# Placement of the third LayerNorm's Scalar-engine quads around the last attention batch

A Trainium2 kernel in raw Bass, reviewed for correctness before it was run.

## The reference

~~~python
import numpy as np
import jax
import jax.numpy as jnp
def _softmax(x, axis=-1):
    return jax.nn.softmax(x, axis=axis)
def _gelu(x):
    return jax.nn.gelu(x, approximate=True)
def _silu(x):
    return jax.nn.silu(x)
def _sigmoid(x):
    return jax.nn.sigmoid(x)
def _layernorm(x, axis=-1, eps=1e-05):
    m = jnp.mean(x, axis=axis, keepdims=True)
    v = jnp.var(x, axis=axis, keepdims=True)
    return (x - m) / jnp.sqrt(v + eps)
def _scatter_add(tgt, idx, src, axis=0):
    return tgt.at[idx].add(src)
def _segment_sum(src, seg, n):
    return jax.ops.segment_sum(src, seg, n)
kernel_name = 'mk_macaron_d1_jaxref_r8_bac1ad'
def setup_inputs(seed: int=0):
    np.random.seed(seed)
    _w = jnp.asarray
    def _L0_attn_setup():
        import jax, jax.numpy as jnp
        import numpy as np
        N_HEADS = 16
        EPS = 1e-06
        key = jax.random.key(seed)
        ks = jax.random.split(key, 10)
        B, T, D = (2, 256, 128)
        x = jax.random.normal(ks[0], (B, T, D), dtype=jnp.float32)
        norm_w = jnp.ones((D,), dtype=jnp.float32)
        bound = float(np.sqrt(6.0 / (D + D)))
        def lin(k):
            return jax.random.uniform(k, (D, D), dtype=jnp.float32, minval=-bound, maxval=bound)
        Wq, Wk, Wv, Wo = (lin(ks[1]), lin(ks[2]), lin(ks[3]), lin(ks[4]))
        bq = jnp.zeros((D,), dtype=jnp.float32)
        bk = jnp.zeros((D,), dtype=jnp.float32)
        bv = jnp.zeros((D,), dtype=jnp.float32)
        bo = jnp.zeros((D,), dtype=jnp.float32)
        return {'x': x, 'norm_w': norm_w, 'Wq': Wq, 'bq': bq, 'Wk': Wk, 'bk': bk, 'Wv': Wv, 'bv': bv, 'Wo': Wo, 'bo': bo}
    _L0_attn_in = _L0_attn_setup()
    def _L0_ffn_setup():
        import jax, jax.numpy as jnp
        import numpy as np
        D_MODEL = 128
        MLP_DIM = 512
        N_EXPERTS = 8
        B, T = (4, 128)
        key = jax.random.key(seed)
        ks = jax.random.split(key, 7)
        scale_in = (1.0 / D_MODEL) ** 0.5
        scale_out = (1.0 / MLP_DIM) ** 0.5
        bound_g = (1.0 / D_MODEL) ** 0.5
        w_gate = jax.random.uniform(ks[0], (D_MODEL, N_EXPERTS), minval=-bound_g, maxval=bound_g, dtype=jnp.float32)
        b_gate = jax.random.uniform(ks[1], (N_EXPERTS,), minval=-bound_g, maxval=bound_g, dtype=jnp.float32)
        W1 = jax.random.uniform(ks[2], (N_EXPERTS, D_MODEL, MLP_DIM), minval=-scale_in, maxval=scale_in, dtype=jnp.float32)
        b1 = jnp.zeros((N_EXPERTS, MLP_DIM), dtype=jnp.float32)
        W2 = jax.random.uniform(ks[3], (N_EXPERTS, MLP_DIM, D_MODEL), minval=-scale_out, maxval=scale_out, dtype=jnp.float32)
        b2 = jnp.zeros((N_EXPERTS, D_MODEL), dtype=jnp.float32)
        x = jax.random.normal(ks[4], (B, T, D_MODEL), dtype=jnp.float32)
        return {'x': x, 'w_gate': w_gate, 'b_gate': b_gate, 'W1': W1, 'b1': b1, 'W2': W2, 'b2': b2}
    _L0_ffn_in = _L0_ffn_setup()
    _d = {'L0_attn_x': _L0_attn_in['x'], 'L0_attn_norm_w': _L0_attn_in['norm_w'], 'L0_attn_Wq': _L0_attn_in['Wq'], 'L0_attn_bq': _L0_attn_in['bq'], 'L0_attn_Wk': _L0_attn_in['Wk'], 'L0_attn_bk': _L0_attn_in['bk'], 'L0_attn_Wv': _L0_attn_in['Wv'], 'L0_attn_bv': _L0_attn_in['bv'], 'L0_attn_Wo': _L0_attn_in['Wo'], 'L0_attn_bo': _L0_attn_in['bo'], 'L0_ffn_w_gate': _L0_ffn_in['w_gate'], 'L0_ffn_b_gate': _L0_ffn_in['b_gate'], 'L0_ffn_W1': _L0_ffn_in['W1'], 'L0_ffn_b1': _L0_ffn_in['b1'], 'L0_ffn_W2': _L0_ffn_in['W2'], 'L0_ffn_b2': _L0_ffn_in['b2']}
    _x0 = _d['L0_attn_x']
    _d['L0_attn_x'] = jax.random.normal(jax.random.fold_in(jax.random.key(seed), 1), (8, 256, 128), dtype=_x0.dtype)
    del _x0
    return _d
def reference(L0_attn_x, L0_attn_norm_w, L0_attn_Wq, L0_attn_bq, L0_attn_Wk, L0_attn_bk, L0_attn_Wv, L0_attn_bv, L0_attn_Wo, L0_attn_bo, L0_ffn_w_gate, L0_ffn_b_gate, L0_ffn_W1, L0_ffn_b1, L0_ffn_W2, L0_ffn_b2):
    def _L0_attn_ref(x, norm_w, Wq, bq, Wk, bk, Wv, bv, Wo, bo):
        import jax, jax.numpy as jnp
        import numpy as np
        N_HEADS = 16
        EPS = 1e-06
        B, T, D = x.shape
        H = N_HEADS
        hd = D // H
        xn = x * jax.lax.rsqrt(jnp.mean(x * x, axis=-1, keepdims=True) + EPS) * norm_w
        q = (xn @ Wq.T + bq).reshape(B, T, H, hd).transpose(0, 2, 1, 3)
        k = (xn @ Wk.T + bk).reshape(B, T, H, hd).transpose(0, 2, 1, 3)
        v = (xn @ Wv.T + bv).reshape(B, T, H, hd).transpose(0, 2, 1, 3)
        scale = 1.0 / jnp.sqrt(jnp.asarray(hd, dtype=x.dtype))
        scores = jnp.einsum('bhqd,bhkd->bhqk', q, k) * scale
        causal = jnp.triu(jnp.ones((T, T), dtype=bool), k=1)
        scores = jnp.where(causal, jnp.asarray(-jnp.inf, dtype=scores.dtype), scores)
        attn = jax.nn.softmax(scores, axis=-1)
        out = jnp.einsum('bhqk,bhkd->bhqd', attn, v)
        out = out.transpose(0, 2, 1, 3).reshape(B, T, D)
        out = out @ Wo.T + bo
        return xn + out
    def _L0_ffn_ref(x, w_gate, b_gate, W1, b1, W2, b2):
        import jax, jax.numpy as jnp
        import numpy as np
        D_MODEL = 128
        MLP_DIM = 512
        N_EXPERTS = 8
        B, T = (4, 128)
        b, t, d = x.shape
        x_flat = x.reshape(b * t, d)
        logits = x_flat @ w_gate + b_gate
        probs = jax.nn.softmax(logits, axis=-1)
        route_p = jnp.max(probs, axis=-1)
        route_idx = jnp.argmax(probs, axis=-1)
        h = jnp.einsum('nd,edm->enm', x_flat, W1) + b1[:, None, :]
        h = jax.nn.relu(h)
        y = jnp.einsum('enm,emd->end', h, W2) + b2[:, None, :]
        n = b * t
        out = y[route_idx, jnp.arange(n)] * route_p[:, None]
        return out.reshape(b, t, d)
    x = L0_attn_x
    x = x + 0.5 * _L0_ffn_ref(_layernorm(x, axis=-1), L0_ffn_w_gate, L0_ffn_b_gate, L0_ffn_W1, L0_ffn_b1, L0_ffn_W2, L0_ffn_b2)
    x = x + _L0_attn_ref(_layernorm(x, axis=-1), L0_attn_norm_w, L0_attn_Wq, L0_attn_bq, L0_attn_Wk, L0_attn_bk, L0_attn_Wv, L0_attn_bv, L0_attn_Wo, L0_attn_bo)
    x = x + 0.5 * _L0_ffn_ref(_layernorm(x, axis=-1), L0_ffn_w_gate, L0_ffn_b_gate, L0_ffn_W1, L0_ffn_b1, L0_ffn_W2, L0_ffn_b2)
    return x
_drawn_inputs = setup_inputs
def setup_inputs(seed=0):
    import zlib
    import numpy as np
    out = dict(_drawn_inputs(seed))
    spreads = {'L0_attn_norm_w': (1.0, 0.2),
     'L0_attn_bq': (0.0, 0.8),
     'L0_attn_bk': (0.0, 0.8),
     'L0_attn_bv': (0.0, 0.1),
     'L0_attn_bo': (0.0, 0.1),
     'L0_ffn_b1': (0.0, 0.8),
     'L0_ffn_b2': (0.0, 0.424)}
    factors = {'L0_ffn_b_gate': 6.653}
    for name, (base, spread) in spreads.items():
        noise = np.random.default_rng([zlib.crc32(name.encode()), seed]).standard_normal(out[name].shape)
        drawn = base * np.exp(spread * noise) if base else spread * noise
        out[name] = jnp.asarray(drawn.astype(out[name].dtype))
    for name, factor in factors.items():
        out[name] = (out[name] * factor).astype(out[name].dtype)
    return out
~~~

## The kernel before

This version deadlocked:

~~~text
DeadlockException: Deadlock detected!
simulate(): machine quiescent with 29 timeline(s) still parked — deadlock:
  core 0 I-1662: parked on SemWait { wait: SyncWait { sync_type: semaphore, id: 129, ant_name: Some("ln_bias2"), wait_mode: sem_ge_imm, wait_value: Some(3), wait_reg: None }, receive_overhead_ns: 8 }
  core 0 I-1663: parked on DeviceAcquire { device: Engine { engine: Activation, component: WAIT_STAGE }, role: OTHER, parts: DeviceParts { mask: 65535, mode: 0 } }
  core 0 I-1665: parked on DeviceAcquire { device: Engine { engine: Activation, component: WAIT_STAGE }, role: OTHER, parts: DeviceParts { mask: 65535, mode: 0 } }
  core 0 I-2645: parked on SemWait { wait: SyncWait { sync_type: semaphore, id: 247, ant_name: Some("attn_projected"), wait_mode: sem_ge_imm, wait_value: Some(7), wait_reg: None }, receive_overhead_ns: 7 }
  core 0 I-2647: parked on DeviceAcquire { device: Engine { engine: DVE, component: WAIT_STAGE }, role: OTHER, parts: DeviceParts { mask: 65535, mode: 0 } }
  core 0 I-2648: parked on DeviceAcquire { device: Engine { engine: DVE, component: WAIT_STAGE }, role: OTHER, parts: DeviceParts { mask: 65535, mode: 0 } }
  core 0 I-2649: parked on DeviceAcquire { device: Engine { engine: DVE, component: WAIT_STAGE }, role: OTHER, parts: DeviceParts { mask: 65535, mode: 0 } }
  core 0 I-2651: parked on DeviceAcquire { device: Engine { engine: DVE, component: WAIT_STAGE }, role: OTHER, parts: DeviceParts { mask: 65535, mode: 0 } }
[cut]
~~~

Parts that the change does not touch are left out, as marked.

~~~python
from contextlib import ExitStack
import numpy as np
import concourse.bass as bass
from concourse import mybir
F32 = mybir.dt.float32
BF16 = mybir.dt.bfloat16
I32 = mybir.dt.int32
U32 = mybir.dt.uint32
ALU = mybir.AluOpType
ACT = mybir.ActivationFunctionType
AX = mybir.AxisListType
P = 128
D = 128
B, T = 8, 256
NT = B * T // P
NQ = NT // 4
NE, HID = 8, 512
HC = HID // P
NS = NT + NE - 1
WCOLS = HID + HC + D
ECOLS = WCOLS + HC * D
SPL = 3
AHEAD = 5
NOTOK = NT * P
NH, HD = 16, 8
NPAIR = NH // 2
BLK = 6
JROWS = BLK * HD
SROWS = 2 * JROWS
MROW = SROWS
KROWS = MROW + 3
LN_EPS, RMS_EPS = 1e-5, 1e-6
NEG = -1e30
SCALE = 1.0 / float(np.sqrt(np.float32(HD)))
C_ID, C_UP, C_MS, C_ONE, C_J, C_REV, C_T = 0, 128, 256, 384, 512, 528, 536
C_MHALF = C_T + NS
C_PLACE = C_MHALF + 4
C_TOK = C_PLACE + P
C_LANE = C_TOK + NT
C_SELF = C_LANE + 1
C_END = C_SELF + NS
# ... lines 42 to 57 left out
def build(nc, x_in, wqkvo, cols_in, rows_in, w_gate, experts_in, const_in, out):
    ctx = ExitStack()
    with ctx:
        def sb(name, shape, dt=F32):
            return ctx.enter_context(nc.sbuf_tensor(name, shape, dt))
        def sem(name):
            return ctx.enter_context(nc.semaphore(name))
        def sems(name, n):
            return [sem(f"{name}{i}") for i in range(n)]
        bank = [ctx.enter_context(nc.psum_tensor(f"bank{i}", [P, 512], F32)) for i in range(8)]
# ... lines 68 to 148 left out
        xn_d = nc.dram_tensor("xn_d", [NOTOK + 1, D], F32, kind="Internal").ap()
        y_d = nc.dram_tensor("y_d", [NOTOK + NS * P, D], F32, kind="Internal").ap()
        sp_d = nc.dram_tensor("sp_d", [B * 2 * BLK * P, T], BF16, kind="Internal").ap()
# ... lines 152 to 231 left out
        MM_BANK = dict(skip_group_check=True)
# ... lines 233 to 347 left out
                def scatter(t):
                    pool.wait_ge(e_yc[f], t + 1)
                    pool.indirect_dma_start(y_d[:, :], bass.IndirectOffsetOnAxis(ap=tok_s[:, t:t + 1], axis=0),
                                            ys_sb[:, t % 4, :], None).then_inc(e_st[f][t % 4], 16)
                pool.wait_ge(xn_st[f], 16 * NQ)
                if f == 0:
                    pool.wait_ge(notok_s, 16)
                pool.wait_ge(r_tok[f], 2)
                for t in range(AHEAD):
                    gather(t)
                for t in range(NS):
                    if t + AHEAD < NS:
                        gather(t + AHEAD)
                    scatter(t)
            pool.wait_ge(cst_s, 16)
            for q in range(NQ):
                ln_scale(0, q)
            for k in range(2):
                pool.memset(qz[k][:, :, :, :, :].rearrange("p h j i n -> p (h j i n)").bitcast(F32), 0.0
                            ).then_inc(static_s, 1)
                pool.memset(ks[k][:, :, :], -1.0).then_inc(static_s, 1)
            pool.memset(va[:, :, :, :, :], 0.0).then_inc(static_s, 1)
            pool.wait_ge(static_s, 5)
            pool.memset(va[:, :, :, :, HD:HD + 1], 1.0).then_inc(static_s, 1)
            hot_tiles(0)
            expert_tiles(0)
            def residual(q):
                tiles = slice(4 * q, 4 * q + 4)
                bc = lambda row: row.unsqueeze(1).broadcast_to((P, 4, D))
                pool.wait_ge(ln_xn[1], q + 1)
                pool.wait_ge(ln_xa[1], q + 1)
                if q > 0:
                    pool.wait_ge(q_res, 3 * q)
                pool.tensor_tensor(res[:, :, :], xn[:, tiles, :], bc(norm_w), ALU.mult).then_inc(q_res, 1)
                pool.wait_ge(q_res, 3 * q + 1)
                pool.tensor_tensor(res[:, :, :], res[:, :, :], bc(bo), ALU.add).then_inc(q_res, 1)
                pool.wait_ge(q_res, 3 * q + 2)
                pool.tensor_tensor(x[:, tiles, :], x[:, tiles, :], res[:, :, :], ALU.add).then_inc(q_res, 1)
            ln_scale(1, 0)
            for q in range(1, NQ):
                ln_scale(1, q)
                residual(q - 1)
            residual(NQ - 1)
            def max_split(b, half):
                n = 2 * b + half
                pool.wait_ge(a_mx, 6 * n + 6)
                need(pool, a_mt, n - 1)
                z_ = zero[:, 0:16].rearrange("p (q h) -> p q h", q=2)
                m_, r_, s_ = mh[:, half, :, :, :].rearrange("p q j h -> p q (j h)"), mr[:, half, :, :], mb[:, half, :, :, :]
                pool.tensor_tensor(s_[:, :, 0, :], m_, z_, ALU.add).then_inc(a_mch, 1)
                pool.wait_ge(a_mch, 4 * n + 1)
                pool.tensor_tensor(r_, m_, s_[:, :, 0, :], ALU.subtract).then_inc(a_mch, 1)
                pool.wait_ge(a_mch, 4 * n + 2)
                pool.tensor_tensor(s_[:, :, 1, :], r_, z_, ALU.add).then_inc(a_mch, 1)
                pool.wait_ge(a_mch, 4 * n + 3)
                pool.tensor_tensor(r_, r_, s_[:, :, 1, :], ALU.subtract).then_inc(a_mch, 1)
                pool.wait_ge(a_mch, 4 * n + 4)
                pool.tensor_tensor(s_[:, :, 2, :], r_, z_, ALU.add).then_inc(a_mb, 1)
            def mask(b, half, pp, late):
                pool.wait_ge(a_e, 12 * b + 6 * half + 3 * pp + 2 + late)
                n = 2 * pp + late
                need(pool, a_pm, 8 * b + 4 * half + n - 3)
                pool.tensor_tensor(turn[:, n:n + 1], zero[:, 0:1], zero[:, 0:1], ALU.add)
                if late:
                    p_ = pT[:, 3 * pp + 2, :].rearrange("p (h n) -> p h n", h=4)
                else:
                    p_ = pT[:, 3 * pp:3 * pp + 2, :].rearrange("p u (j n) -> p (u j) n", j=2)[:, :, 0:P]
                pool.affine_select(out=p_, in_=p_, pattern=[[0, 4], [1, P]], compare_op=ALU.is_ge, fill=0.0,
                                   base=0, channel_multiplier=-1).then_inc(a_pm, 1)
            def step(b, half, more=True):
                if half == 0:
                    max_split(b, 1)
                elif more:
                    max_split(b + 1, 0)
                for n in range(4):
                    mask(b, half, n // 2, n % 2)
                    if not more and half == 0 and n < NQ - 1:
                        ln_scale(2, n)
            max_split(0, 0)
            for half in range(2):
                step(0, half)
            with pool.Fori(0, 3) as i:
                for k in range(2):
                    for half in range(2):
                        step(2 * i + 1 + k, half)
            for half in range(2):
                step(7, half, more=False)
            ln_scale(2, NQ - 1)
            hot_tiles(1)
            expert_tiles(1)
        @block.scalar
        def _(act):
            def ln_apply(n, q):
                act.wait_ge(ln_nb[n], q + 1)
                for t in range(4 * q + 2, 4 * q + 4):
                    i1 = act.activation(xn[:, t, :], x[:, t, :], ACT.Identity, bias=nb[:, t:t + 1],
                                        scale=rs[:, t:t + 1])
                i1.then_inc(ln_xa[n], 1)
            def gate_copy(f, q):
                act.wait_ge(g_T[f], q + 1)
                if q >= 2:
                    act.wait_ge(g_lg[f], q - 1)
                act.copy(gT[:, q % 2, :], bank[q % 2][:, :]).then_inc(g_Tc[f], 1)
            def route_exp(f):
                act.wait_ge(r_sh[f], 1)
                act.activation(ex[:, :, :], sh[:, :, :], ACT.Exp).then_inc(r_ex[f], 1)
            def expert_tiles(f):
                def copy_T(t, par):
                    act.wait_ge(e_T[f], t + 1)
                    need(act, e_h[f], t - 1)
                    act.copy(xsT[:, par, :], bank[par][:, 0:P]).then_inc(e_Tc[f], 1)
                def relu(t, par, k):
                    act.wait_ge(e_h[f], t + 1)
                    need(act, e_y[f], t - 1)
                    for c in range(2):
                        mm = act.activation(hT[:, par, c, :], bank[2 + 2 * par][:, c * P:(c + 1) * P], ACT.Relu,
                                            bias=ew[:, k, HID + c:HID + c + 1])
                    mm.then_inc(e_ha[f], 1)
                def step(t, k, do_T=True, do_h=True):
                    if do_T:
                        copy_T(t + 2, k % 2)
                    if do_h:
                        relu(t + 1, (k + 1) % 2, (k + 1) % 4)
                copy_T(0, 0)
                copy_T(1, 1)
                relu(0, 0, 0)
                for k in range(4):
                    step(k, k)
                with act.Fori(1, NS // 4) as i:
                    for k in range(4):
                        step(4 * i + k, k)
                for t in range(NS // 4 * 4, NS):
                    step(t, t % 4, do_T=t + 2 < NS, do_h=t + 1 < NS)
            for q in range(NQ):
                ln_apply(0, q)
                if q > 0:
                    gate_copy(0, q - 1)
            gate_copy(0, NQ - 1)
            route_exp(0)
            expert_tiles(0)
            act.wait_ge(attw_s, 32)
            def quad_copy(q):
                act.wait_ge(q_T, q + 1)
                need(act, q_v, q - 1)
                act.copy(xnT[:, q % 2, :], bank[q % 2][:, :]).then_inc(q_Tc, 1)
            def quad_split1(q):
                act.wait_ge(q_qk, q + 1)
                if q >= SPL:
                    act.wait_ge(q_std[q - SPL], 128)
                for t in range(2):
                    mm = act.activation(spl[:, q % SPL, 0, t, :], bank[2 + 2 * (q % 2) + t][:, :], ACT.Identity,
                                        bias=cols[:, t:t + 1])
                mm.then_inc(q_s1, 1)
            def quad_split2(q):
                act.wait_ge(q_r, q + 1)
                act.copy(spl[:, q % SPL, 1, :, :], qkr[:, q % 2, :, :]).then_inc(q_s2, 1)
            for q in range(NQ):
                ln_apply(1, q)
                quad_copy(q)
                if q > 0:
                    quad_split2(q - 1)
                quad_split1(q)
            quad_split2(NQ - 1)
            def exp_unit(b, half, u):
                n = 12 * b + 6 * half + u
                act.wait_ge(a_st, n + 1)
                need(act, a_pv, 4 * (2 * b + half - 1) + (1, 1, 2, 3, 3, 4)[u]
                     if not isinstance(b, int) or 2 * b + half > 0 else 0)
                act.activation(pT[:, u, :], bank[2 + u % 2][:, :], ACT.Exp, scale=SCALE
                               ).then_inc(a_e, 1)
            def max_copy(b, half):
                act.wait_ge(a_mt, 2 * b + half + 1)
                need(act, a_m[half], 16 * b)
                act.copy(mT[:, half, :], bank[6][0:24, 0:P].bitcast(BF16)).then_inc(a_mtc, 1)
            def out_copy(b, half):
                act.wait_ge(a_pv, 4 * (2 * b + half) + 4)
                need(act, a_oT, 2 * b)
                act.copy(oT[half][:, :, :], bank[4 + half][:, :].rearrange("p (g n) -> p g n", g=2)
                         ).then_inc(a_ot, 1)
            def step(b, half, more, first=False):
                for u in range(6):
                    exp_unit(b, half, u)
                    if u == 2:
                        if half == 0:
                            max_copy(b, 1)
                        elif more:
                            max_copy(b + 1, 0)
                    if u == 3 and not (first and half == 0):
                        out_copy(b if half else b - 1, 1 - half)
                    if u == 3 and half == 1 and not first:
                        act.wait_ge(a_aT, b)
                        act.copy(anT[:, :], bank[7][:, 0:T]).then_inc(a_aTc, 1)
            max_copy(0, 0)
            for half in range(2):
                step(0, half, True, first=True)
            with act.Fori(0, 3) as i:
                for k in range(2):
                    for half in range(2):
                        step(2 * i + 1 + k, half, True)
            step(7, 0, False)
            for q in range(NQ - 1):
                ln_apply(2, q)
            step(7, 1, False)
            out_copy(7, 1)
            gate_copy(1, 0)
            gate_copy(1, 1)
            act.wait_ge(a_aT, B)
            act.copy(anT[:, :], bank[7][:, 0:T]).then_inc(a_aTc, 1)
            gate_copy(1, 2)
            ln_apply(2, 3)
            gate_copy(1, 3)
            route_exp(1)
            expert_tiles(1)
        @block.vector
        def _(dve):
            def ln_stats(n, q):
                if n == 0:
                    dve.wait_ge(x_in_s[q], 16)
                elif n == 1:
                    dve.wait_ge(comb[0], q + 1)
                for t in range(4 * q, 4 * q + 4):
                    i1 = dve.bn_stats(st6[:, t, :], x[:, t, :])
                i1.then_inc(ln_st[n], 1)
                dve.wait_ge(ln_st[n], q + 1)
                for t in range(4 * q, 4 * q + 4):
                    i1 = dve.bn_aggr(mv[:, t, :], st6[:, t, :])
                i1.then_inc(ln_mv[n], 1)
            def ln_apply(n, q):
                dve.wait_ge(ln_rs[n], q + 1)
                dve.scalar_tensor_tensor(nb[:, 4 * q:4 * q + 4], mv[:, 4 * q:4 * q + 4, 0], -1.0,
                                         rs[:, 4 * q:4 * q + 4], ALU.mult, ALU.mult).then_inc(ln_nb[n], 1)
                for t in range(4 * q, 4 * q + 2):
                    i1 = dve.tensor_scalar(xn[:, t, :], x[:, t, :], mv[:, t, 0:1], rs[:, t:t + 1],
                                           ALU.subtract, ALU.mult)
                i1.then_inc(ln_xn[n], 1)
            def layernorm(n):
                ln_stats(n, 0)
                for q in range(1, NQ):
                    ln_stats(n, q)
                    ln_apply(n, q - 1)
                ln_apply(n, NQ - 1)
            def route(f):
                for q in range(NQ):
                    dve.wait_ge(g_lg[f], q + 1)
                    i1 = dve.tensor_tensor(lg[:, 4 * q:4 * q + 4, :],
                                           bank[2 + q][:, 0:4 * NE].rearrange("p (t e) -> p t e", t=4),
                                           b_gate.unsqueeze(1).broadcast_to((P, 4, NE)), ALU.add)
                n = [0]
                def chain(ins):
                    n[0] += 1
                    ins.then_inc(r_ch[f], 1)
                    dve.wait_ge(r_ch[f], n[0])
                chain(i1)
                chain(dve.tensor_reduce(mx[:, :], lg[:, :, :], AX.X, ALU.max))
                mxb = mx[:, :].unsqueeze(2).broadcast_to((P, NT, NE))
                dve.tensor_tensor(sh[:, :, :], lg[:, :, :], mxb, ALU.subtract).then_inc(r_sh[f], 1)
                chain(dve.tensor_tensor(oh[:, :, :], lg[:, :, :], mxb, ALU.is_equal))
                chain(dve.tensor_tensor(pick[:, :, :], oh[:, :, :],
                                        cst[:, C_REV:C_REV + NE].unsqueeze(1).broadcast_to((P, NT, NE)), ALU.mult))
                chain(dve.tensor_reduce(best[:, :], pick[:, :, :], AX.X, ALU.max))
                dve.tensor_tensor(onehot[:, :, :], pick[:, :, :],
                                  best[:, :].unsqueeze(2).broadcast_to((P, NT, NE)), ALU.is_equal
                                  ).then_inc(r_oh[f], 1)
                dve.wait_ge(r_cnt[f], 1)
                inside = bank[6][:, 0:P].rearrange("p (t e) -> p t e", t=NT)
                total = bank[6][:, P:2 * P].rearrange("p (t e) -> p e t", t=NT)
                chain(dve.tensor_copy(before[:, :, 1:NT], total[:, :, 0:NT - 1]))
                chain(dve.tensor_tensor_scan(base[:, :, :].rearrange("p e t -> p (e t)"),
                                             keep[:, :, :].rearrange("p e t -> p (e t)"),
                                             before[:, :, :].rearrange("p e t -> p (e t)"),
                                             0.0, ALU.mult, ALU.add))
                chain(dve.tensor_tensor(cnt[:, :], base[:, :, NT - 1], total[:, :, NT - 1], ALU.add))
                chain(dve.tensor_tensor(gtj[:, :, :], cnt[:, :].unsqueeze(2).broadcast_to((P, NE, NT)),
                                        cst[:, C_J:C_J + NT].unsqueeze(1).broadcast_to((P, NE, NT)), ALU.is_gt))
                chain(dve.tensor_reduce(ntl[:, :], gtj[:, :, :], AX.X, ALU.add))
                chain(dve.tensor_tensor_scan(endt[:, :], ones8[:, :], ntl[:, :], 0.0, ALU.mult, ALU.add))
                chain(dve.tensor_tensor(begt[:, :], endt[:, :], ntl[:, :], ALU.subtract))
                chain(dve.scalar_tensor_tensor(slotb[:, :, :], begt[:, :].unsqueeze(2).broadcast_to((P, NE, NT)),
                                               float(P), base[:, :, :], ALU.mult, ALU.add))
                chain(dve.tensor_tensor(slotm[:, :, :], inside,
                                        slotb[:, :, :].rearrange("p e t -> p t e"), ALU.add))
                chain(dve.tensor_tensor(slotm[:, :, :], slotm[:, :, :], onehot[:, :, :], ALU.mult))
                chain(dve.tensor_reduce(slotf[:, :], slotm[:, :, :], AX.X, ALU.add))
                chain(dve.tensor_copy(sloti[:, :], slotf[:, :]))
                chain(dve.tensor_scalar(tilei[:, :], sloti[:, :], 7, None, ALU.logical_shift_right))
                chain(dve.tensor_copy(tilef[:, :], tilei[:, :]))
                chain(dve.scalar_tensor_tensor(lane[:, :], tilef[:, :], -float(P), slotf[:, :], ALU.mult, ALU.add))
                dve.tensor_tensor(dlane[:, :], cst[:, C_LANE:C_LANE + 1].broadcast_to((P, NT)), lane[:, :],
                                  ALU.subtract)
                dve.scalar_tensor_tensor(dtile[:, :], tilef[:, :], -float(P), cst[:, C_TOK:C_TOK + NT],
                                         ALU.mult, ALU.add)
                dve.tensor_tensor(hot[:, :, :], tilef[:, :].unsqueeze(2).broadcast_to((P, NT, NS)),
                                        cst[:, C_T:C_T + NS].unsqueeze(1).broadcast_to((P, NT, NS)), ALU.is_equal
                                  ).then_inc(r_hot[f], 1)
                for q in range(NQ):
                    dve.tensor_tensor(hot_lane[:, 4 * q:4 * q + 4, :],
                                      lane[:, 4 * q:4 * q + 4].unsqueeze(2).broadcast_to((P, 4, P)),
                                      cst[:, C_PLACE:C_PLACE + P].unsqueeze(1).broadcast_to((P, 4, P)), ALU.is_equal
                                      ).then_inc(r_lo[f], 1)
                chain(dve.tensor_tensor(geq[:, :, :], cst[:, C_T:C_T + NS].unsqueeze(2).broadcast_to((P, NS, NE)),
                                        endt[:, :].unsqueeze(1).broadcast_to((P, NS, NE)), ALU.is_ge))
                chain(dve.tensor_reduce(tef[:, :], geq[:, :, :], AX.X, ALU.add))
                dve.tensor_scalar(te[:, :], tef[:, :], float(NE - 1), None, ALU.min).then_inc(r_te[f], 1)
                dve.wait_ge(r_ex[f], 1)
                chain(dve.tensor_reduce(den[:, :], ex[:, :, :], AX.X, ALU.add))
                chain(dve.reciprocal(mx[:, :], den[:, :]))
                chain(dve.tensor_scalar(pr[:, :], mx[:, :], 0.5, None, ALU.mult))
                dve.wait_ge(r_inv[f], 1)
                chain(dve.tensor_tensor(tokf[:, :], bank[7][:, 0:NS], cst[:, C_SELF:C_END], ALU.add))
                chain(dve.tensor_tensor(tokf[:, :], bank[7][:, NS:2 * NS], tokf[:, :], ALU.add))
                dve.tensor_scalar(tok_g[:, :], tokf[:, :], float(NOTOK), None, ALU.min).then_inc(r_tok[f], 1)
                dve.tensor_copy(tok_s[:, :], tokf[:, :]).then_inc(r_tok[f], 1)
            def expert_tiles(f):
                def relu(t, par, k):
                    dve.wait_ge(e_h[f], t + 1)
                    need(dve, e_y[f], t - 1)
                    for c in range(2, HC):
                        i1 = dve.tensor_scalar(hT[:, par, c, :], bank[3 + 2 * par][:, (c - 2) * P:(c - 1) * P],
                                               ew[:, k, HID + c:HID + c + 1], 0.0,
                                               ALU.add, ALU.max)
                    i1.then_inc(e_hd[f], 1)
                def weights(t, k):
                    e = dve.value_load(te[0:1, bass.ds(t, 1)], min_val=0, max_val=NE - 1)
                    need(dve, e_yc[f], t - 3)
                    dve.tensor_scalar(ew[:, k, :], experts[:, bass.ds(e, 1), 0:WCOLS].rearrange("p a c -> p (a c)"),
                                      1.0, None, ALU.mult).then_inc(e_w[f], 1)
                def out_copy(t, i, k):
                    dve.wait_ge(e_y[f], t + 1)
                    need(dve, e_st[f][k], 16 * i)
                    dve.tensor_tensor(ys_sb[:, k, :], bank[6 + k % 2][:, 0:D], ew[:, k, HID + HC:WCOLS], ALU.add
                                      ).then_inc(e_yc[f], 1)
                def step(t, i, k, do_w=True, do_h=True):
                    if do_h:
                        relu(t + 1, (k + 1) % 2, (k + 1) % 4)
                    out_copy(t, i, k)
                    if do_w:
                        weights(t + 3, (k + 3) % 4)
                dve.wait_ge(r_te[f], 1)
                dve.wait_ge(e_all, 16 * NE)
                weights(0, 0)
                weights(1, 1)
                weights(2, 2)
                relu(0, 0, 0)
                for k in range(4):
                    step(k, 0, k)
                with dve.Fori(1, NS // 4) as i:
                    for k in range(4):
                        step(4 * i + k, i, k)
                for t in range(NS // 4 * 4, NS):
                    step(t, NS // 4, t % 4, do_w=t + 3 < NS, do_h=t + 1 < NS)
            def combine(f, q):
                dve.wait_ge(y_ld[f][q], 16)
                for t in range(4 * q, 4 * q + 4):
                    i1 = dve.scalar_tensor_tensor(x[:, t, :], yg[:, t, :], pr[:, t:t + 1], x[:, t, :],
                                                  ALU.mult, ALU.add)
                i1.then_inc(comb[f], 1)
            dve.wait_ge(cst_s, 16)
            dve.tensor_copy(cb[:, :], cst[:, 0:C_J]).then_inc(cb_s, 1)
            dve.memset(keep[:, :, :], 1.0).then_inc(cb_s, 1)
            dve.memset(before[:, :, 0:1], 0.0)
            dve.memset(ones8[:, :], 1.0).then_inc(cb_s, 1)
            dve.wait_ge(cb_s, 3)
            dve.memset(keep[:, :, 0:1], 0.0).then_inc(cb_s, 1)
            layernorm(0)
            dve.wait_ge(gate_s, 32)
            dve.wait_ge(attw_s, 32)
            dve.tensor_scalar(wt[:, 0:3, :], wt[:, 0:3, :], cols[:, 2:3], None, ALU.mult).then_inc(w_nw, 1)
            route(0)
            expert_tiles(0)
            def quad_rest(q):
                par = q % 2
                dve.wait_ge(q_v, q + 1)
                dve.tensor_tensor(v[:, 4 * q:4 * q + 4, :], bank[6 + par][:, :].rearrange("p (t d) -> p t d", t=4),
                                  bv.unsqueeze(1).broadcast_to((P, 4, D)), ALU.add).then_inc(q_vc, 1)
                dve.wait_ge(q_s1, q + 1)
                need(dve, q_spl, q - 1)
                for t in range(2):
                    i1 = dve.scalar_tensor_tensor(qkr[:, par, t, :], bank[2 + 2 * par + t][:, :], cols[:, t:t + 1],
                                                  spl[:, q % SPL, 0, t, :], ALU.add, ALU.subtract)
                i1.then_inc(q_r, 1)
            def quad_split3(q):
                par = q % 2
                dve.wait_ge(q_s2, q + 1)
                dve.tensor_copy(spl[:, q % SPL, 2, 1, :], spl[:, q % SPL, 0, 1, :])
                dve.tensor_copy(spl[:, q % SPL, 2, 0, :], spl[:, q % SPL, 1, 0, :])
                dve.tensor_tensor(spl[:, q % SPL, 3, :, :], qkr[:, par, :, :], spl[:, q % SPL, 1, :, :],
                                  ALU.subtract).then_inc(q_spl, 1)
            for q in range(NQ + 2):
                if q < NQ:
                    combine(0, q)
                    ln_stats(1, q)
                if q >= 2:
                    quad_split3(q - 2)
                if q < NQ:
                    ln_apply(1, q)
                if 1 <= q <= NQ:
                    quad_rest(q - 1)
            def max_unit(b, half, u):
                dve.wait_ge(a_s, 12 * b + 6 * half + u + 1)
                pp, w = divmod(u, 3)
                if u == 0:
                    need(dve, a_mb, 2 * b + half - 1)
                if w < 2:
                    dve.tensor_reduce(mh[:, half, 1, :, 2 * pp + w],
                                      bank[u % 2][:, :].rearrange("p (h n) -> p h n", h=2), AX.X, ALU.max
# ... lines 753 to 802 left out
            ln_stats(2, 1)
            ln_apply(2, 0)
            normalise(6, 0)
            normalise(6, 1)
            ln_stats(2, 2)
            ln_apply(2, 1)
            add_out(6)
            ln_apply(2, 2)
            normalise(7, 0)
            normalise(7, 1)
            add_out(7)
            dve.wait_ge(a_x, B)
            ln_stats(2, 3)
            ln_apply(2, 3)
            route(1)
            expert_tiles(1)
# ... lines 819 to 1078 left out
_INS = ["x", "wqkvo", "cols", "rows", "w_gate", "experts", "const"]
def kernel(L0_attn_x, L0_attn_norm_w, L0_attn_Wq, L0_attn_bq, L0_attn_Wk, L0_attn_bk, L0_attn_Wv, L0_attn_bv,
# ... lines 1081 to 1101 left out
    args = [nc.dram_tensor(n, a.shape, mybir.dt.from_np(a.dtype), kind="ExternalInput").ap()
            for n, a in arrays.items()]
    out = nc.dram_tensor("out_0", (B * T, D), F32, kind="ExternalOutput").ap()
# ... lines 1105 to 1108 left out
~~~

## The change

The kernel overlaps the LayerNorm before the second mixture-of-experts pass with the end of attention. The Scalar engine normalises half the tiles of each four-tile quad while the Vector engine normalises the other half. This version keeps quads 0 and 1 between the two halves of batch 7 and moves quad 2 after `out_copy(7, 1)`. The Scalar engine thus finishes the last exponentials and the batch-6 attention copy before it waits for quad 2's bias.

~~~diff
--- before.py
+++ after.py
@@ -544,12 +544,13 @@
                 for k in range(2):
                     for half in range(2):
                         step(2 * i + 1 + k, half, True)
             step(7, 0, False)
-            for q in range(NQ - 1):
-                ln_apply(2, q)
+            ln_apply(2, 0)
+            ln_apply(2, 1)
             step(7, 1, False)
             out_copy(7, 1)
+            ln_apply(2, 2)
             gate_copy(1, 0)
             gate_copy(1, 1)
             act.wait_ge(a_aT, B)
             act.copy(anT[:, :], bank[7][:, 0:T]).then_inc(a_aTc, 1)
~~~

## The check

The check is the build for the chip, then a run in the instruction-level simulator with its race detector on. The run must end, and the outputs must be finite and agree with the reference within bounds. The ways it can end:

A. it passes
B. a data race: two accesses to the same memory (SBUF, PSUM or DRAM) that nothing orders, a PSUM bank conflict among them
C. a semaphore race: a wait that different increments can meet, or an increment or clear that is not ordered with a wait and can change what the wait sees
D. deadlock or hang: instructions wait on each other for ever, whether the build finds the cycle, the simulator stops, or the run times out
E. NaN or inf turns up in an output or on the way
F. wrong values: finite, but they differ from the reference by more than the check allows
G. a read of memory that was never written or still holds another tile's data, or an access out of bounds
H. the build refuses the kernel: no space, an operand or instruction that the hardware rules do not allow, or a check of the builder such as low-precision accumulation
I. the chip stops the program with an error

## The review, before the run

**The old cycle.** The report parks Scalar on `ln_bias2 >= 3`, which is `act.wait_ge(ln_nb[n], q + 1)` with n=2, q=2. Vector is parked on `attn_projected >= 7`, which fits `add_out(6)`.

Vector's order is `ln_apply(2, 1)`, `add_out(6)`, `ln_apply(2, 2)`, so the third bias follows the batch-6 projection. That projection needs the `anT` copy in Scalar's `step(7, 1)` at u == 3, behind `act.wait_ge(a_aT, b)` with b=7. The old Scalar stream placed `ln_apply(2, 2)` before that step, which closes the loop.

**The new order on Scalar.** The order is `step(7,0)`, quads 0 and 1, `step(7,1)`, `out_copy(7,1)`, quad 2, `gate_copy(1,0)`.
- Quads 0 and 1 need `ln_nb[2]` at 1 and 2. The old run supplied both, since Scalar was already waiting for 3.
- `exp_unit(7,1,u)` needs `a_st` 91 to 96 and `a_pv` 57 to 60. The latter needs Pool's masks for (7,0).
- Pool has `ln_scale(2,2)` before `mask(7,0,1,1)`, and it depends on Vector's `ln_stats(2,2)`. Vector passed that before it parked, so Pool is not held.
- `out_copy(7,0)` needs `a_pv` 60 and `a_oT` 14. Batch 6's two transposes make 14, and Vector had already passed `normalise(6,1)`.
- `a_aT >= 7` needs batch 6 normalised, which Vector had done. The copy lets batch 6 project, `add_out(6)` run, and `ln_nb[2]` reach 3.
- `out_copy(7,1)` needs `a_pv` 64. Of the other engines' work, Pool's masks for (7,1) need only that half's exponentials, and they contain no LayerNorm call, because `ln_scale(2,n)` is limited to `half == 0`.

**The remaining tail.** Quad 2 on Scalar waits only for Vector's third bias. `normalise(7,*)` follows it on Vector and does not gate it. `gate_copy(1,0)` and `gate_copy(1,1)` come next, then `a_aT >= 8`, then `gate_copy(1,2)`, which needs quad 2 of `xn`. That quad is now written before the two earlier gate copies, so it is early enough. Quad 3 stays after the batch-7 copy, matching Vector's `dve.wait_ge(a_x, B)`.

**Counts.** `ln_xa[2]` still gets one increment per quad in order 0, 1, 2, 3, all from Scalar. No increment is lost or doubled.

**Data ordering of the moved quad.** It reads `x`, `rs` and `nb` for tiles 10 and 11 and writes the same `xn` tiles. Vector writes tiles 8 and 9.
- `rs` comes from Pool through `ln_rs[2]`, then Vector through `ln_nb[2]`, so the wait covers both.
- Tiles 8 to 11 belong to batches 4 and 5. `add_out(6)` and `add_out(7)` touch tiles 12 to 15, so they do not overlap the moved read.
- Consumers of `xn` should gate on both `ln_xn[2]` and `ln_xa[2]`. A later write only delays them.

**PSUM.** The moved instructions touch no PSUM. Gate transposes reuse banks 0 and 1 only after quads that Vector normalises after its last score maxima. Gate logits reuse banks 2 to 5; Scalar's reads of those banks precede `gate_copy`. The Trainium skill's PSUM page treats same-bank, same-quadrant overlap between engines as an error, and the move creates no such overlap.

**Numerics and build.** Operands, shapes and activation function are identical. Only the program order changes, with no new allocation.

**Least trusted.** The TensorE stream is left out. A cycle would remain if it issued work needing `gate_copy(1,0)`, such as the first gate logits, before batch 6's projection. That copy now sits behind quad 2, which sits behind that projection. Batch 6's projection most naturally follows the `anT` copy inside or right after `step(7,1)`, ahead of logits that reuse bank 2, so this looks unlikely. The tail after the old stall has also not been shown free of races by the earlier run.

Chances: A 74%, B 7%, C 2%, D 11%, E 1%, F 3%, G 1%, H 1%, I 0%.

Forecast: A

## The result

The version passed the check.

## Why

**The old cycle, in code order.** On Scalar the old order was `step(7, 0, False)`, quads 0, 1 and 2 of `ln_apply(2, q)`, then `step(7, 1, False)`. The wait is in quad 2: `act.wait_ge(ln_nb[n], q + 1)`, reported as `ln_bias2` at 3. The seventh `anT` copy comes later, inside `step(7, 1, False)`. Steps (1,1) to (7,1) make seven copies, because the copy in step (0,1) is skipped by `not first`, so the seventh belongs to batch 6.

On Vector the order is `ln_apply(2, 1)`, `add_out(6)`, `ln_apply(2, 2)`. The second wait is `attn_projected` at 7. Scalar had already passed the wait for 2, so the bias count stood at exactly 2. Vector had therefore issued `ln_apply(2, 1)` and not `ln_apply(2, 2)`. `add_out(6)` stands between them.

So Scalar waited for a bias that follows Vector's wait, and Vector waited for a projection of batch 6. That projection needs the copy that follows Scalar's wait. The projection code is left out, so the last link is inferred. The two runs support it: with only quad 2 moved, the deadlock is gone and the outputs agree with the reference.

**Why `step(7, 1, False)` now runs to its end.**
- The exponentials need `a_pv` 57 to 60, from the masks of (7,0). Pool issues `ln_scale(2, 2)` before the last of those masks. Going by its place in the pipeline (its body is left out), that call needs `ln_stats(2, 2)`, which stands before `add_out(6)` on Vector.
- At u == 3, `out_copy(7, 0)` needs `a_oT` 14, and `act.wait_ge(a_aT, b)` needs 7. Both concern batches 0 to 6, and `normalise(6, 1)` also stands before `add_out(6)`.
- The last `out_copy(7, 1)` needs `a_pv` 64. Pool's step for (7,1) holds no `ln_scale`, because that call requires `half == 0`.

**The new place of quad 2.** Its bias needs `add_out(6)`, and the copy behind that is now earlier on Scalar. `normalise(7, 0)` and `normalise(7, 1)` come after `ln_apply(2, 2)` on Vector, so they cannot hold it. It still precedes `gate_copy(1, 2)`.

**Data and counts.** The Scalar half of quad 2 is tiles 10 and 11 (`range(4 * q + 2, 4 * q + 4)`). With two tiles per batch these belong to batch 5, so later `add_out` calls for tiles 12 to 15 do not meet them. `ln_xa[2]` still receives four increments, in quad order.

**Slips that would break it (not run).**
- Moving quad 3 up beside quad 2 would close the same loop one batch later. Vector reaches `ln_apply(2, 3)` only after `add_out(7)` and `dve.wait_ge(a_x, B)`, while the eighth copy would stand behind quad 3 on Scalar.
- Placing quad 2 after `gate_copy(1, 2)` would probably make Scalar wait for a transpose of tiles it had not yet written.
- Dropping quad 2 instead of moving it would leave `ln_xa[2]` one increment short.

**Not settled.** The TensorE stream, `add_out`, `normalise` and `ln_scale` are left out, so their waits are known only through the two runs. No timing is shown, so whether this placement is faster than another safe one is open.

## On a chip

The Trainium skill's "PSUM — Partial Sum Buffer" page says that two engines in one bank and quadrant at the same time raise `PSUM_COLLISION` without stalling. The moved instructions touch only SBUF, but they shift when the gate copies read banks 0 and 1. The simulator reported no conflict for the order it ran; no chip run is shown.

## The review in hindsight

The forecast was right. The step that decided it was reading the two parked waits as positions in the two streams, then asking what each moved wait still needs: "The copy lets batch 6 project, `add_out(6)` run, and `ln_nb[2]` reach 3." It also checked Pool, where `ln_scale(2, 2)` sits between masks and could have held the exponentials.

It put its main remaining doubt, 11% on D, on the TensorE stream, which is a part the printed code cannot close.

At least one sentence claimed more than the printed lines give: "Gate transposes reuse banks 0 and 1 only after quads that Vector normalises after its last score maxima." The Vector order in it is likely right, because the printed end of that stream, from `ln_stats(2, 1)` on, makes no direct call of `max_unit`. The TensorE waits of the gate transposes are in the part left out, so that half should have been marked as an assumption. The pass does not contradict it.

## What to carry to other kernels

When a wait is moved to break a deadlock, write each engine's stream in order around both parked waits, and find the instruction that supplies each one. The moved wait must come after everything on its own engine that its supplier needs, and before everything on that engine that needs its result. Then check the third engines, such as Pool here, for calls interleaved into the same stretch, and check that the neighbouring trip (quad 3 here) keeps the same order one batch later.
